# A change to a kernel

A Trainium2 kernel in Tile. Each change is traced through the code before it is run; then its result is given, and at the end why.

## The reference

~~~python
import numpy as np
import jax
import jax.numpy as jnp
def _softmax(x, axis=-1):
    return jax.nn.softmax(x, axis=axis)
def _gelu(x):
    return jax.nn.gelu(x, approximate=True)
def _silu(x):
    return jax.nn.silu(x)
def _sigmoid(x):
    return jax.nn.sigmoid(x)
def _layernorm(x, axis=-1, eps=1e-05):
    m = jnp.mean(x, axis=axis, keepdims=True)
    v = jnp.var(x, axis=axis, keepdims=True)
    return (x - m) / jnp.sqrt(v + eps)
def _scatter_add(tgt, idx, src, axis=0):
    return tgt.at[idx].add(src)
def _segment_sum(src, seg, n):
    return jax.ops.segment_sum(src, seg, n)
kernel_name = 'mk_gnn_resnorm_d1_gnn_r8_5393a1'
def setup_inputs(seed: int=0):
    np.random.seed(seed)
    _w = jnp.asarray
    def _rec_inputs():
        import jax
        import jax.numpy as jnp
        _gk = jax.random.key(seed)
        x = -0.000202 + 1 * jax.random.normal(jax.random.fold_in(_gk, 1), (6250, 128), jnp.float32)
        _s = jax.random.randint(jax.random.fold_in(_gk, 2), (100000,), 0, 6250, jnp.int32)
        _d = jax.random.randint(jax.random.fold_in(_gk, 3), (100000,), 0, 6250, jnp.int32)
        _loop = jnp.arange(6250, dtype=jnp.int32)
        src = jnp.concatenate([_s, _d, _loop])
        dst = jnp.concatenate([_d, _s, _loop])
        _o = jnp.argsort(dst, stable=True)
        src = src[_o]
        dst = dst[_o]
        edge_attr_32 = 0.000196303 + 1.00016 * jax.random.normal(jax.random.fold_in(_gk, 12), (206250, 32), jnp.float32)
        edge_attr_32_n2 = 0.000196303 + 1.00016 * jax.random.normal(jax.random.fold_in(_gk, 13), (206250, 32), jnp.float32)
        edge_weight = jax.random.uniform(jax.random.fold_in(_gk, 14), (206250,), jnp.float32, 0.0, 0.999999)
        return (x, src, dst, edge_attr_32, edge_attr_32_n2, edge_weight)
    x, src, dst, edge_attr_32, edge_attr_32_n2, edge_weight = _rec_inputs()
    def _L0_gnn_setup():
        import jax, jax.numpy as jnp
        import numpy as np
        N_NODES = 6250
        N_EDGES = 100000
        D = 128
        D_RAD = 32
        D_SPH = 32
        NUM_HEADS = 8
        HEAD_DIM = D // NUM_HEADS
        AVG_NUM_NEIGHBORS = 16.0
        key = jax.random.key(seed)
        ks = jax.random.split(key, 17)
        s = lambda fan_in: 1.0 / np.sqrt(fan_in)
        return {'node_feats': jax.random.normal(ks[0], (N_NODES, D), jnp.float32), 'edge_feats': jax.random.normal(ks[1], (N_EDGES, D_RAD), jnp.float32), 'chi_scalar': jax.random.normal(ks[2], (N_EDGES, D_SPH), jnp.float32), 'cutoffs': jax.random.uniform(ks[3], (N_EDGES,), jnp.float32), 'senders': jax.random.randint(ks[4], (N_EDGES,), 0, N_NODES, jnp.int32), 'receivers': jax.random.randint(ks[5], (N_EDGES,), 0, N_NODES, jnp.int32), 'rad_W1': jax.random.normal(ks[6], (D_RAD, D), jnp.float32) * s(D_RAD), 'rad_b1': jnp.zeros((D,), jnp.float32), 'rad_W2': jax.random.normal(ks[7], (D, D), jnp.float32) * s(D), 'rad_b2': jnp.zeros((D,), jnp.float32), 'sph_W1': jax.random.normal(ks[8], (D_SPH, D), jnp.float32) * s(D_SPH), 'sph_b1': jnp.zeros((D,), jnp.float32), 'sph_W2': jax.random.normal(ks[9], (D, D), jnp.float32) * s(D), 'sph_b2': jnp.zeros((D,), jnp.float32), 'Wq': jax.random.normal(ks[10], (D, D), jnp.float32) * s(D), 'Wk': jax.random.normal(ks[11], (D, D), jnp.float32) * s(D), 'Wv': jax.random.normal(ks[12], (D, D), jnp.float32) * s(D)}
    _L0_gnn_all = _L0_gnn_setup()
    _L0_gnn_in = {k: v for k, v in _L0_gnn_all.items() if k in ('rad_W1', 'rad_b1', 'rad_W2', 'rad_b2', 'sph_W1', 'sph_b1', 'sph_W2', 'sph_b2', 'Wq', 'Wk', 'Wv')}
    del _L0_gnn_all
    return {'x': x, 'src': src, 'dst': dst, 'edge_attr_32': edge_attr_32, 'edge_attr_32_n2': edge_attr_32_n2, 'edge_weight': edge_weight, 'L0_gnn_rad_W1': _L0_gnn_in['rad_W1'], 'L0_gnn_rad_b1': _L0_gnn_in['rad_b1'], 'L0_gnn_rad_W2': _L0_gnn_in['rad_W2'], 'L0_gnn_rad_b2': _L0_gnn_in['rad_b2'], 'L0_gnn_sph_W1': _L0_gnn_in['sph_W1'], 'L0_gnn_sph_b1': _L0_gnn_in['sph_b1'], 'L0_gnn_sph_W2': _L0_gnn_in['sph_W2'], 'L0_gnn_sph_b2': _L0_gnn_in['sph_b2'], 'L0_gnn_Wq': _L0_gnn_in['Wq'], 'L0_gnn_Wk': _L0_gnn_in['Wk'], 'L0_gnn_Wv': _L0_gnn_in['Wv']}
def reference(x, src, dst, edge_attr_32, edge_attr_32_n2, edge_weight, L0_gnn_rad_W1, L0_gnn_rad_b1, L0_gnn_rad_W2, L0_gnn_rad_b2, L0_gnn_sph_W1, L0_gnn_sph_b1, L0_gnn_sph_W2, L0_gnn_sph_b2, L0_gnn_Wq, L0_gnn_Wk, L0_gnn_Wv):
    import jax
    import jax.numpy as jnp
    def _L0_gnn_ref(node_feats, edge_feats, chi_scalar, cutoffs, senders, receivers, rad_W1, rad_b1, rad_W2, rad_b2, sph_W1, sph_b1, sph_W2, sph_b2, Wq, Wk, Wv):
        import jax, jax.numpy as jnp
        import numpy as np
        N_NODES = 6250
        N_EDGES = 100000
        D = 128
        D_RAD = 32
        D_SPH = 32
        NUM_HEADS = 8
        HEAD_DIM = D // NUM_HEADS
        AVG_NUM_NEIGHBORS = 16.0
        n_nodes = node_feats.shape[0]
        w_ij = jax.nn.silu(edge_feats @ rad_W1 + rad_b1) @ rad_W2 + rad_b2
        w_ij = w_ij + (jax.nn.silu(chi_scalar @ sph_W1 + sph_b1) @ sph_W2 + sph_b2)
        w_ij = w_ij.reshape(-1, NUM_HEADS, HEAD_DIM)
        q_i = (node_feats @ Wq).reshape(-1, NUM_HEADS, HEAD_DIM)[receivers]
        k_j = (node_feats @ Wk).reshape(-1, NUM_HEADS, HEAD_DIM)[senders]
        alpha = (q_i * w_ij * k_j).sum(axis=-1) / jnp.sqrt(jnp.float32(HEAD_DIM))
        alpha = alpha * cutoffs[:, None]
        v_j = (node_feats @ Wv)[senders].reshape(-1, NUM_HEADS, HEAD_DIM)
        out = jax.ops.segment_sum(alpha[..., None] * v_j, receivers, num_segments=n_nodes) / AVG_NUM_NEIGHBORS
        return out.reshape(-1, NUM_HEADS * HEAD_DIM)
    x = _layernorm(x + _L0_gnn_ref(x, edge_attr_32, edge_attr_32_n2, edge_weight, src, dst, L0_gnn_rad_W1, L0_gnn_rad_b1, L0_gnn_rad_W2, L0_gnn_rad_b2, L0_gnn_sph_W1, L0_gnn_sph_b1, L0_gnn_sph_W2, L0_gnn_sph_b2, L0_gnn_Wq, L0_gnn_Wk, L0_gnn_Wv), axis=-1)
    return x
_drawn_inputs = setup_inputs
def setup_inputs(seed=0):
    import zlib
    import numpy as np
    out = dict(_drawn_inputs(seed))
    spreads = {'L0_gnn_rad_b1': (0.0, 0.646),
     'L0_gnn_rad_b2': (0.0, 0.392),
     'L0_gnn_sph_b1': (0.0, 0.578),
     'L0_gnn_sph_b2': (0.0, 0.361)}
    factors = {}
    for name, (base, spread) in spreads.items():
        noise = np.random.default_rng([zlib.crc32(name.encode()), seed]).standard_normal(out[name].shape)
        drawn = base * np.exp(spread * noise) if base else spread * noise
        out[name] = jnp.asarray(drawn.astype(out[name].dtype))
    for name, factor in factors.items():
        out[name] = (out[name] * factor).astype(out[name].dtype)
    return out
~~~

## The kernel

This version passes the check below. Parts that the changes do not touch are left out, as marked.

~~~python
import math
from contextlib import ExitStack
import numpy as np
import concourse.bass as bass
import concourse.tile as tile
from concourse import mybir
from concourse.bass import ds
from concourse.masks import make_identity
from concourse._compat import with_exitstack
F32 = mybir.dt.float32
BF16 = mybir.dt.bfloat16
U8 = mybir.dt.uint8
I32 = mybir.dt.int32
AF = mybir.ActivationFunctionType
OP = mybir.AluOpType
AX = mybir.AxisListType
PSUM = bass.MemoryType.PSUM
DRAM = bass.MemoryType.DRAM
SP = mybir.EngineType.SP
ACT = mybir.EngineType.Activation
WAIT = mybir.DependencyInfo(mybir.DependencyClass.Sync, mybir.DependencyReason.DATA)
P = 128
N = 6250
D = 128
# ... lines 25 to 27 left out
E = 206250
GT = 16
QT = 4
NQ = GT // QT
NG = math.ceil(E / (P * GT))
NT = NG * GT
EG = P * GT
EQ = P * QT
QUADS = math.ceil(E / EQ)
NB = math.ceil(N / P)
NBC = 7
ROWS = (NB + 1) * P
W = 32
LB = 4
# ... lines 42 to 55 stand in the diff
NEIGHBORS = 16.0
EPS = 1e-5
SCALE = 1.0 / (math.sqrt(HD) * NEIGHBORS)
@with_exitstack
def gnn_kernel(ctx, tc, x, src, dst, weight, edges, rad_W1, rad_b1, rad_W2, rad_b2,
               sph_W1, sph_b1, sph_W2, sph_b2, Wq, Wk, Wv, out):
    nc = tc.nc
    const = ctx.enter_context(tc.tile_pool(name="const", bufs=1))
    dram = ctx.enter_context(tc.tile_pool(name="dram", bufs=1, space=DRAM))
    kv_tab = dram.tile([NB * P, 2 * D], F32, name="kv_tab")
    rel_lin = dram.tile([NT, P], BF16, name="rel_lin")
# ... lines 67 to 69 left out
    dst_i = const.tile([P, NT], I32, name="dst_i")
    src_i = const.tile([P, NT], I32, name="src_i")
    src_x = const.tile([P, math.ceil(XQ / NQ) * GT], I32, name="src_x")
    at_i = const.tile([ROW_TILES, P], I32, name="at_i")
    scale = const.tile([P, NT], F32, name="scale")
# ... lines 75 to 83 left out
    row = const.tile([P, 1], F32, name="row")
# ... lines 85 to 88 left out
    gb_i = const.tile([1, NG], I32, name="gb_i")
    off = const.tile([P, NG, NQ], F32, name="off")
    rowq = const.tile([P, NG], F32, name="rowq")
    rowp = const.tile([P, NG], F32, name="rowp")
    gb = const.tile([P, NG], F32, name="gb")
    step = const.tile([P, NG - 1], F32, name="step")
    ends = const.tile([P, 8], F32, name="ends")
    general = const.tile([1, 1], I32, name="general")
    gp = ctx.enter_context(tc.tile_pool(name="group", bufs=2))
    ep = ctx.enter_context(tc.tile_pool(name="edge", bufs=2))
    aux = ctx.enter_context(tc.tile_pool(name="aux", bufs=1, space=PSUM))
    side = aux.tile([P, QT * P], F32, name="side")
    colp, rowwp = side[:, :P], side[:, P:P + 1]
    alphas = side[:, 2 * P:2 * P + QT * HEADS].rearrange("p (t h) -> p t h", h=HEADS)
    def quad_of(name, bufs, width=D):
        return ep.tile([P, QT, width], F32, name=name, bufs=bufs)
    def gather(o, table, index):
        return nc.gpsimd.indirect_dma_start(
            out=o, out_offset=None, in_=table,
            in_offset=bass.IndirectOffsetOnAxis(ap=index, axis=0))
    order = [g * NQ + j for g in range(NG) for j in (0, 2, 1, 3) if g * NQ + j < QUADS]
    row_at = [ROW_FIRST + (n + 1) * (ROW_LAST - ROW_FIRST) // ROW_TILES for n in range(ROW_TILES)]
# ... lines 111 to 130 stand in the diff
    def gathers(q, marks=()):
        kv = quad_of("kv", RING, 2 * D)
        for t in range(QT - 1 if q in row_quads else QT):
            o = gather(kv[:, t, :], kv_tab, src_i[:, q * QT + t:q * QT + t + 1])
            if marks:
                tc.add_manual_dep(o.ins, marks[t].ins.name, WAIT, reason="no gather ahead of TensorE")
# ... lines 137 to 176 stand in the diff
        return [(slice(0, QT - 1), kv_of[q][:, :QT - 1, :]), (slice(QT - 1, QT), row_of[q])]
    def load_feats(g, mark=None):
        feats_of[g] = gp.tile([P, EG // 2], F32, name="feats", bufs=3)
        o = nc.sync.dma_start(feats_of[g], edges[g])
        if mark is not None:
# ... lines 182 to 189 stand in the diff
    def pick(g):
        n = quads_in(g)
        pick_of[g] = gp.tile([P, NQ, W], F32, name="pick")
        nc.vector.tensor_tensor(
            pick_of[g][:, :n, :], colp[:, None, :W].to_broadcast([P, n, W]),
            off[:, g, :n, None].to_broadcast([P, n, W]), op=OP.is_equal)
    def turn_q(g, pt):
        n = quads_in(g)
        o = nc.tensor.matmul(pt[:, :n * W], x_of[g], pick_of[g][:, :n, :], start=True, stop=True)
        for m in made:
            tc.declare_no_dep(o.ins, m.ins, reason="VectorE has read it")
        xT_of[g] = gp.tile([P, P], F32, name="xT")
        return lambda: nc.scalar.activation(xT_of[g][:, :n * W], pt[:, :n * W], AF.Copy)
    def make_q(g, pt):
        n = quads_in(g) * W
        nc.tensor.matmul(pt[:n, :D], xT_of[g][:, :n], wq, start=True, stop=True)
        q_of[g] = gp.tile([P, D], F32, name="q")
        return lambda: nc.scalar.activation(q_of[g][:n, :], pt[:n, :D], AF.Copy)
    def one_hots_T(g):
        hotT_of[g] = gp.tile([P, EQ], F32, name="hotT")
        nc.vector.tensor_tensor(hotT_of[g], relb_of[g], rowwp.to_broadcast([P, EQ]),
                                op=OP.is_equal)
    def one_hots(g):
        hot_of[g] = gp.tile([P, GT, W], F32, name="hot", bufs=3)
        nc.vector.tensor_tensor(
            hot_of[g], rel[:, g * GT:(g + 1) * GT, None].to_broadcast([P, GT, W]),
            colp[:, None, :W].to_broadcast([P, GT, W]), op=OP.is_equal)
    def rows_from(table, at):
# ... lines 218 to 225 stand in the diff
            tc.add_manual_dep(o.ins, mark.ins.name, WAIT, reason="one signal of TensorE a quad")
    manual = ctx.enter_context(ExitStack())
    manual.enter_context(tc.manual_schedule())
    nc.sync.dma_start(src_x, src[:, :math.ceil(XQ / NQ) * GT])
    nc.scalar.dma_start(wkv[:, :D], Wk)
    nc.scalar.dma_start(wkv[:, D:], Wv)
    nc.scalar.dma_start(wq, Wq)
    make_identity(nc, ident)
    nc.gpsimd.iota(col, pattern=[[1, P]], base=0, channel_multiplier=0,
                   allow_small_or_imprecise_dtypes=True)
    nc.gpsimd.iota(row, pattern=[[1, 1]], base=0, channel_multiplier=1,
                   allow_small_or_imprecise_dtypes=True)
    nc.vector.memset(ones, 1.0)
    nc.vector.memset(eps, EPS)
# ... lines 240 to 243 left out
    with tc.tile_pool(name="nodes", bufs=1) as nodes, \
            tc.tile_pool(name="nodes_ps", bufs=2, space=PSUM) as nps:
        chunks = [(c, min(QT, NB - c)) for c in range(0, NB, QT)]
        quads_x = order[:XQ]
# ... lines 248 to 251 left out
        for i, w in enumerate((rad_W1, sph_W1, rad_W1, sph_W1)):
            smalls.append((w1[i * R:(i + 1) * R, :], w))
        def load_nodes(k):
            c, n = chunks[k]
            xs = ep.tile([P, EQ], F32, name="act", bufs=8).rearrange("p (t d) -> p t d", d=D)
            xs_of[k] = xs
            full = min(n, N // P - c)
# ... lines 259 to 261 left out
            if full < n:
                nc.vector.memset(xs[:, full, :], 0.0)
                nc.sync.dma_start(xs[:N - (c + full) * P, full, :], x[(c + full) * P:, :])
# ... lines 265 to 268 left out
        def turn(k, n):
            pt = nps.tile([P, QT, P], F32, name="pt", bufs=3)
            for i in range(n):
                nc.tensor.transpose(pt[:, i, :], xs_of[k][:, i, :], ident)
            xT_of[k] = nodes.tile([P, QT, P], F32, name="xT", bufs=4)
            nc.scalar.activation(xT_of[k][:, :n, :], pt[:, :n, :], AF.Copy)
        def k_and_v(k, n):
            kvs = quad_of("kv", RING, 2 * D)
            for h in range(0, n, 2):
                m = min(2, n - h)
                pk = nps.tile([P, 2, 2 * D], F32, name="pk", bufs=3)
# ... lines 280 to 287 left out
        qb = nodes.tile([P, NG, NQ], F32, name="qb")
        relT = nodes.tile([P, math.ceil(NT / P), P], BF16, name="relT")
        df = rel[:1, :NG * NQ]
        b_in = nodes.tile([3, 2, D], F32, name="b_in")
        b_left = nodes.tile([3, D], F32, name="b_left")
        b_part = nodes.tile([3, D], BF16, name="b_part")
        b_all = nodes.tile([3, D], F32, name="b_all")
        b_row = nodes.tile([3, 3], F32, name="b_row")
        for i, b in enumerate((rad_b2, sph_b2)):
            smalls.append((b_in[:, i, :], b[None, :].to_broadcast([3, D])))
        def bias_rows():
            nc.vector.tensor_tensor(b_left, b_in[:, 0, :], b_in[:, 1, :], op=OP.add)
            for i in range(3):
                nc.vector.tensor_copy(b_part, b_left)
                nc.vector.tensor_scalar(b_row[:, i:i + 1], row[:3], float(i), None, op0=OP.is_equal)
                if i == 0:
                    nc.vector.tensor_scalar(b_all, b_part, b_row[:, 0:1], None, op0=OP.mult)
                else:
                    nc.vector.scalar_tensor_tensor(b_all, b_part, b_row[:, i:i + 1], b_all,
                                                   op0=OP.mult, op1=OP.add)
# ... lines 308 to 310 left out
        rows_f = nodes.tile([P, ROW_TILES], F32, name="rows_f")
        def row_bytes():
            for k, i in enumerate(row_at):
                c = order[i] * QT + QT - 1
                nc.vector.tensor_scalar(rows_f[:, k:k + 1], src_i[:, c:c + 1],
                                        float(ROW_BYTES), None, op0=OP.mult)
        def turn_rows():
            pt = nps.tile([P, QT, P], F32, name="pt", bufs=3)
            nc.tensor.transpose(pt[:ROW_TILES, 0, :], rows_f, ident)
            nc.vector.tensor_copy(at_i, pt[:ROW_TILES, 0, :])
        def firsts():
            nc.vector.tensor_copy(df, dst_i[:1, ::QT])
        def starts():
            pq = nps.tile([P, NG * NQ], F32, name="pb", bufs=1)
            nc.tensor.matmul(pq, ones[:1, :], df, start=True, stop=True)
            nc.vector.tensor_scalar(qb.rearrange("p g j -> p (g j)"), pq, float(N - W), 0.0,
                                    op0=OP.min, op1=OP.max)
        def receivers(part):
            g = slice(part * NG // 4, (part + 1) * NG // 4)
# ... lines 330 to 335 left out
        def tables():
            nc.vector.tensor_scalar(gb, qb[:, :, 0], float(N - P), None, op0=OP.min)
            nc.vector.tensor_scalar(gb_i, gb[:1], float(D * 4), None, op0=OP.mult)
            load_x(0)
            for j in range(NQ):
                b = slice(j * W, (j + 1) * W)
                nc.vector.tensor_scalar(roww[b, :], row[b, :], float(j * W), None, op0=OP.subtract)
                nc.vector.tensor_tensor(rowq[b], qb[b, :, j], gb[b], op=OP.subtract)
            nc.vector.tensor_scalar(rowq, rowq, roww, None, op0=OP.add)
            nc.vector.tensor_tensor(off, gb[:, :, None].to_broadcast([P, NG, NQ]), qb, op=OP.subtract)
            nc.vector.tensor_scalar(off, off, row, None, op0=OP.add)
            nc.vector.tensor_copy(rowwp, roww)
            nc.vector.tensor_copy(colp, col)
        def steps():
            nc.vector.tensor_tensor(step, gb[:, 1:], gb[:, :NG - 1], op=OP.subtract)
            nc.vector.tensor_scalar(rowp[:, 1:], step, -1.0, row, op0=OP.mult, op1=OP.add)
            nc.vector.memset(rowp[:, :1], -1.0)
        def turn_rel(t):
            n = min(P, NT - t)
            pt = nps.tile([P, QT, P], F32, name="pt", bufs=3)
# ... lines 356 to 369 left out
        def first_q(f):
            q0.append(nps.tile([P, NG * NQ], F32, name="pb", bufs=1)[:, :P])
            f(0, q0[-1])()
        n = len(chunks)
        beside.update({n + 1: [lambda: pick(0)], n + 2: [lambda: first_q(turn_q), lambda: one_hots_T(0)],
                       n + 3: [lambda: one_hots(0)], n + 4: [lambda: first_q(make_q)], n + 5: [bias_rows],
                       n + 6: [row_bytes], n + 7: [turn_rows]})
        for part in range(1, 4):
            beside.setdefault(7 + part, []).append(lambda part=part: receivers(part))
        for q in quads_x:
            gather_x(q)
        warm = nps.tile([P, NG * NQ], F32, name="pb", bufs=1)
        for _ in range(12):
# ... lines 383 to 390 left out
        for i, (k, n) in enumerate(work):
# ... lines 392 to 396 left out
            if i >= len(chunks):
                kv_of[k[0]] = kvs
                a = (i - len(chunks)) * 5 // 4
                for t in range(a * P + P, min(((i - len(chunks) + 1) * 5 // 4 + 1) * P, NT), P):
                    turn_rel(t)
                for f in beside.get(i, []):
                    f()
                continue
            store(k, kvs)
            if k + 8 < len(chunks):
                load_nodes(k + 8)
            if k == 4:
                nc.sync.dma_start(src_i, src)
# ... lines 410 to 416 stand in the diff
            gathers(q)
# ... lines 418 to 424 stand in the diff
            act_of[q, i] = pp.tile([P, EQ], F32, name="ph", bufs=2)
            return nc.tensor.matmul(act_of[q, i], w1[r0:r0 + R, :],
                                    feats_of[g][r0:r0 + R, c0:c0 + EQ], start=True, stop=True)
        def q_at_edges(q):
            g, j = divmod(q, NQ)
            b = slice(j * W, (j + 1) * W)
            pq_of[q] = pp.tile([P, EQ], F32, name="pq", bufs=2).rearrange("p (t d) -> p t d", d=D)
            made.clear()
            for t in range(QT):
                o = nc.tensor.matmul(pq_of[q][:, t, :], hotT_of[g][b, t * P:(t + 1) * P],
                                     q_of[g][b, :], start=True, stop=True)
                made.append(o)
            return o
        def after(o, mark, reason="one signal of TensorE a quad"):
            tc.add_manual_dep(o.ins, mark.ins.name, WAIT, reason=reason)
        def behind(o, marks, k):
            if marks:
                after(o, marks[k], "a signal of TensorE behind the quad's own")
        def first_layers(q):
            return [hidden_of(q, i) for i in range(2)][-1]
        def silus(q, mark, marks=(), between=None):
            for i in range(2):
                act = ep.tile([P, EQ], F32, name="act", bufs=8)
                o = nc.scalar.activation(act, act_of[q, i], AF.Silu, bias=b1[:, i:i + 1])
                if i == 0:
                    after(o, mark)
                else:
                    behind(o, marks, 0)
                act_of[q, i] = act
                if i == 0 and between:
                    between()
        def weigh(q):
            pw = pp.tile([P, EQ], F32, name="pw", bufs=2)
            nc.tensor.matmul(pw, onesb, brow.rearrange("p t d -> p (t d)"), start=True, stop=False)
            pw = pw_of[q] = pw.rearrange("p (t d) -> p t d", d=D)
            marks = []
            for t in range(QT):
                for i in range(2):
                    o = nc.tensor.matmul(pw[:, t, :], act_of[q, i][:, t * P:(t + 1) * P], w2[:, i, :],
                                         start=False, stop=(t == QT - 1 and i == 1))
                    marks.append(o)
            return marks
        def multiply(q, mark=None, t=slice(0, QT)):
# ... lines 468 to 472 left out
            for u, kv in kv_parts(q, t):
                o = nc.vector.tensor_tensor(kq_of[q][:, u, :], pq_of[q][:, u, :], kv[:, :, :D],
                                            op=OP.mult)
                if mark is not None:
                    after(o, mark)
        def scores(q, t=slice(0, QT), marks=(), weighted=True):
            n = t.stop - t.start
            m = kq_of[q][:, t, :]
            nc.vector.tensor_tensor(m, pw_of[q][:, t, :], m, op=OP.mult)
            alpha = alphas[:, t, :]
            o = nc.vector.tensor_reduce(alpha, m.rearrange("p t (h e) -> p t h e", e=HD), AX.X, OP.add)
            behind(o, marks, 1)
            if not weighted:
                return alpha
            o = nc.vector.tensor_tensor(
                alpha, alpha,
                scale[:, q * QT + t.start:q * QT + t.stop, None].to_broadcast([P, n, HEADS]),
                op=OP.mult)
            behind(o, marks, 2)
            return alpha
        def messages(q, alpha, t=slice(0, QT), marks=()):
            if t.start == 0:
                msg_of[q] = quad_of("msg", XQ)
            for u, kv in kv_parts(q, t):
                n = u.stop - u.start
                o = nc.vector.tensor_tensor(
                    msg_of[q][:, u, :].rearrange("p t (h e) -> p t h e", e=HD),
                    kv[:, :, D:].rearrange("p t (h e) -> p t h e", e=HD),
                    alpha[:, u.start - t.start:u.stop - t.start, :, None].to_broadcast(
                        [P, n, HEADS, HD]), op=OP.mult)
                behind(o, marks, 3)
        def sum_quads(g, t, j=None):
            if g not in po_of:
                po_of[g] = pp.tile([P, D], F32, name="po")
            for j in range(NQ) if j is None else (j,):
# ... lines 508 to 510 left out
        def wide_one_hots(q):
            t = slice(q * QT, (q + 1) * QT)
            d = gp.tile([P, QT], F32, name="d", bufs=NQ)
# ... lines 514 to 518 left out
        def weigh_wide(q):
            for t in range(QT):
                hot = hot_of[q, "wide"][:, t, :]
                nc.scalar.activation(hot, hot, AF.Identity, scale=scale[:, q * QT + t:q * QT + t + 1],
                                     bias=ends[:, 7:8])
# ... lines 524 to 526 left out
        def place(g):
            to = to_of[g] = gp.tile([P, 2, P], F32, name="to" if g < NG - 2 else f"to_{NG - g}",
                                    bufs=2 if g < NG - 2 else 1)
            if g < NG - 1:
                nc.vector.tensor_scalar(to[:, 0, :], colp, rowq[:, g:g + 1], None, op0=OP.is_equal)
            nc.vector.tensor_scalar(to[:, 1, :], colp, rowp[:, g:g + 1], None, op0=OP.is_equal)
        def part_sums(g):
            n = quads_in(g) * W
            part_of[g] = gp.tile([P, D], F32, name="part")
            nc.scalar.activation(part_of[g][:n, :], po_of[g][:n, :], AF.Copy)
        def sum_group(g):
            n, part, to = quads_in(g) * W, part_of[g], to_of[g]
            ph = pp.tile([P, EQ], F32, name="pq", bufs=2)
            nc.tensor.matmul(ph[:, :D], to[:n, 0, :], part[:n, :], start=True, stop=(g == 0))
            if g:
                nc.tensor.matmul(ph[:, :D], to[:, 1, :], tot_of[g - 1], start=False, stop=True)
            tot_of[g] = gp.tile([P, D], F32, name="tot")
            return lambda: nc.scalar.activation(tot_of[g], ph[:, :D], AF.Copy)
        def first_of(g):
            return max(g - (g - (NG - LB)) % LB, 0)
        def moments(g, total, adder=nc.vector, added=False):
            first = first_of(g)
            if g == first:
                y0_of[g] = (gp.tile([P, LB, D], F32, name="y0"), gp.tile([P, LB, 2], F32, name="mv"))
            y0, mv = y0_of[first]
            k = g - first
            if not added:
                adder.tensor_tensor(y0[:, k, :], total, x_of[g], op=OP.add)
            st = gp.tile([P, 6], F32, name="st")
            nc.vector.bn_stats(st, total if added else y0[:, k, :])
            nc.vector.bn_aggr(mv[:, k, :], st)
        def roots(a, b):
            first = first_of(a)
            sd = gp.tile([P, LB], F32, name="sd")
# ... lines 561 to 586 stand in the diff
            nc.vector.tensor_reduce(lo[:, 0:1], values, AX.X, OP.min)
            nc.vector.tensor_reduce(lo[:, 1:2], values, AX.X, OP.max)
            nc.vector.tensor_scalar(lo[:, 0:1], lo[:, 0:1], float(low), None, op0=OP.is_lt)
            nc.vector.scalar_tensor_tensor(o, lo[:, 1:2], float(high), lo[:, 0:1],
                                           op0=OP.is_gt, op1=OP.add)
        checks = [lambda: outside(ends[:, 0:1], rel, 0, W - 1),
                  lambda: outside(ends[:, 1:2], rowq, 0, P - 1),
                  lambda: outside(ends[:, 2:3], step, 0, P),
                  lambda: outside(ends[:, 3:4], gb[:, :1], 0, 0),
                  lambda: outside(ends[:, 4:5], gb[:, NG - 1:], N - P, N - P)]
        def verdict():
            pe = pp.tile([P, D], F32, name="po")
            nc.tensor.matmul(pe[:1, :8], ones[:, :1], ends, start=True, stop=True)
# ... lines 600 to 609 stand in the diff
        pick(1)
        q_at_edges(order[0])
        silus(order[1], first_layers(order[1]))
        multiply(order[0])
        marks = weigh(order[0])
        mark = marks[-1]
        for g in range(NG - 1):
            for slot, j in enumerate((0, 2, 1, 3)):
                q = g * NQ + j
                i = g * NQ + slot
                turned, past, old = None, mark, marks
                if slot == 0 and g == CHECK + len(checks) + 1:
                    verdict()
                if slot == 0:
                    turned = turn_q(g + 1, pp.tile([P, EQ], F32, name="pq", bufs=2))
                if slot == 1 and 2 <= g:
                    turned = sum_group(g - 2)
                if slot == 2:
                    turned = make_q(g + 1, pp.tile([P, EQ], F32, name="pq", bufs=2))
                if 1 <= g:
                    for t in ((), (0, 1), (2,), (3,))[slot]:
                        mark = sum_quads(g - 1, t)
# ... lines 632 to 642 stand in the diff
                messages(q, scores(q, marks=marks), marks=marks)
                if slot == 0:
                    if g + XL < NG:
                        load_x(g + XL, past)
# ... lines 647 to 667 stand in the diff
                    wide_one_hots(order[slot // 2 - 3])
                if g == NG - 2 and slot == 0:
                    wide_one_hots(order[-1])
                    n = nc.values_load(general, min_val=0, max_val=1)
                    place(g)
                    place(NG - 1)
                if g == NG - 3 and slot in (1, 3):
                    weigh_wide(order[slot // 2 - 3])
                if g == NG - 2 and slot == 1:
                    weigh_wide(order[-1])
                load_rows(i)
        g, (a, b, c) = NG - 1, order[-3:]
        halves = (slice(0, QT // 2), slice(QT // 2, QT))
        first_layers(c)
        mark = q_at_edges(b)
        marks = weigh(b)
        turned = sum_group(g - 2)
        for t in range(QT):
            sum_quads(g - 1, t)
        silus(c, mark, marks)
        sd = roots(g - 3, g - 2)
        turned()
        part_sums(g - 1)
# ... lines 691 to 697 stand in the diff
        turned()
        po_of[g] = pp.tile([P, EQ], F32, name="ph", bufs=2)[:, :D]
        nc.tensor.matmul(po_of[g], ident, x_of[g], start=True, stop=False)
        for t in range(QT):
            sum_wide(a, t)
        nc.tensor.matmul(po_of[g], to_of[g][:, 1, :], tot_of[g - 1], start=False, stop=False)
        messages(b, scores(b, weighted=False))
        for t in range(QT):
            sum_wide(b, t)
        moments(g - 2, tot_of[g - 2], nc.gpsimd)
        multiply(c, mark)
# ... lines 709 to 715 stand in the diff
            for t in range(h.start, h.stop):
                sum_wide(c, t, stop=(t == QT - 1))
        moments(g, po_of[g], added=True)
        sd = roots(g, g + 1)
        rs = gp.tile([P, LB], F32, name="rs")
# ... lines 721 to 726 stand in the diff
    def scatter_add(index, values):
        nc.gpsimd.indirect_dma_start(out=acc, out_offset=bass.IndirectOffsetOnAxis(ap=index, axis=0),
                                     in_=values, in_offset=None, compute_op=OP.add)
    def general_group(g):
        with tc.tile_pool(name="lg", bufs=1) as lg, tc.tile_pool(name="lb", bufs=1) as lb, \
                tc.tile_pool(name="lps", bufs=1, space=PSUM) as pp:
            feats = lg.tile([P, EG // 2], F32, name="feats_l")
            nc.sync.dma_start(feats, edges[ds(g, 1)].rearrange("o p e -> (o p) e"))
            cols = ds(g * GT, GT)
            src_g = lg.tile([P, GT], I32, name="src_g")
            nc.vector.tensor_copy(src_g, src_i[:, cols])
            dst_g = lg.tile([P, GT], I32, name="dst_g")
# ... lines 739 to 742 left out
            nc.vector.tensor_copy(scale_g, scale[:, cols])
            for j in range(NQ):
# ... lines 745 to 750 left out
                px = pp.tile([P, QT, P], F32, name="px_l")
# ... lines 752 to 754 left out
                pq = pp.tile([P, QT, D], F32, name="pq_l")
# ... lines 756 to 758 left out
                r0, c0 = 2 * R * (j // 2), EQ * (j % 2)
                act = lb.tile([P, 2, EQ], F32, name="act_l")
                for i in range(2):
                    ph = pp.tile([P, EQ], F32, name="ph_l")
                    r = slice(r0 + i * R, r0 + (i + 1) * R)
                    nc.tensor.matmul(ph, w1[r, :], feats[r, c0:c0 + EQ], start=True, stop=True)
                    nc.scalar.activation(act[:, i, :], ph, AF.Silu, bias=b1[:, i:i + 1])
                pt = pp.tile([P, EQ], F32, name="pt_l")
# ... lines 767 to 769 left out
                nc.vector.tensor_scalar(wt, pt, bsum, None, op0=OP.add)
                pw = pp.tile([P, QT, D], F32, name="pw_l")
# ... lines 772 to 774 left out
                nc.vector.tensor_tensor(m, qe, kv[:, :, :D], op=OP.mult)
                nc.vector.tensor_tensor(m, m, pw, op=OP.mult)
                alpha = lb.tile([P, QT, HEADS], F32, name="alpha_l")
                nc.vector.tensor_reduce(alpha, m.rearrange("p t (h e) -> p t h e", e=HD), AX.X, OP.add)
                nc.vector.tensor_tensor(
                    alpha, alpha,
                    scale_g[:, j * QT:(j + 1) * QT, None].to_broadcast([P, QT, HEADS]), op=OP.mult)
                msg = xe
                nc.vector.tensor_tensor(
                    msg.rearrange("p t (h e) -> p t h e", e=HD),
                    kv[:, :, D:].rearrange("p t (h e) -> p t h e", e=HD),
                    alpha[:, :, :, None].to_broadcast([P, QT, HEADS, HD]), op=OP.mult)
                for t in range(QT):
                    d = dstf_g[:, j * QT + t:j * QT + t + 1]
                    pd = pp.tile([P, P], F32, name="pd")
# ... lines 790 to 793 left out
                    nc.vector.tensor_tensor(earlier, same, before, op=OP.mult)
                    to = lb.tile([P, 4], F32, name="to")
                    nc.vector.tensor_reduce(to[:, 0:1], earlier, AX.X, OP.max)
                    nc.vector.tensor_tensor(to[:, 1:2], spare, d, op=OP.subtract)
                    nc.vector.tensor_tensor(to[:, 2:3], to[:, 1:2], to[:, 0:1], op=OP.mult)
                    to_i = lb.tile([P, 1], I32, name="to_i")
                    nc.vector.tensor_tensor(to_i, to[:, 2:3], d, op=OP.add)
                    ps = pp.tile([P, D], F32, name="ps_l")
                    nc.tensor.matmul(ps, same, msg[:, t, :], start=True, stop=True)
                    part = lb.tile([P, D], F32, name="part_l")
                    nc.scalar.activation(part, ps, AF.Copy)
                    scatter_add(to_i, part)
    def general_rows(r):
        with tc.tile_pool(name="ln", bufs=1) as lp:
            a = lp.tile([P, D], F32, name="a")
            nc.sync.dma_start(a, acc[ds(r, P), :])
            st = lp.tile([P, 6], F32, name="st_l")
            nc.vector.bn_stats(st, a)
            mv = lp.tile([P, 2], F32, name="mv_l")
            nc.vector.bn_aggr(mv, st)
            sd = lp.tile([P, 1], F32, name="sd_l")
            nc.scalar.activation(sd, mv[:, 1:2], AF.Sqrt, bias=eps)
            rs = lp.tile([P, 1], F32, name="rs_l")
            nc.vector.reciprocal(rs, sd)
            y = lp.tile([P, D], F32, name="y_l")
            nc.vector.tensor_scalar(y, a, mv[:, 0:1], rs, op0=OP.subtract, op1=OP.mult)
            nc.sync.dma_start(out[ds(r, P), :], y)
    with tc.If(n == 0, preferred_fallthrough_block=False) as held:
        pass
    with held.Else():
        before = const.tile([P, P], F32, name="before")
        nc.vector.tensor_scalar(before, col, row, None, op0=OP.is_lt)
        spare = const.tile([P, 1], F32, name="spare")
        nc.vector.tensor_scalar(spare, row, float(NB * P), None, op0=OP.add)
        nc.sync.dma_start(acc[:N, :], x)
        with tc.For_i(0, NG, 1) as g:
            general_group(g)
        with tc.For_i(0, N - P, P) as r:
            general_rows(r)
        general_rows(N - P)
# ... lines 834 to 837 left out
def _features(*both):
    halves = [np.pad(np.asarray(v), ((0, NT * P - E), (0, 0))).reshape(NG, 2, EG // 2, R)
              for v in both]
    return np.stack(halves, axis=2).transpose(0, 1, 2, 4, 3).reshape(NG, P, EG // 2)
def kernel(**inputs):
# ... lines 843 to 854 left out
    for name, v in given.items():
        v = np.ascontiguousarray(v)
        arrays[f"in_{name}"] = v
        args.append(nc.dram_tensor(f"in_{name}", v.shape, mybir.dt.from_np(v.dtype),
                                   kind="ExternalInput").ap())
    out = nc.dram_tensor("out_0", (N, D), F32, kind="ExternalOutput").ap()
# ... lines 861 to 863 left out
~~~

## The check

Each version is built for the chip and then run in the instruction-level simulator with its race detector on. The run must end, and the outputs must be finite and agree with the reference within bounds. A version can fail by a data race, a semaphore race, a deadlock, NaN or inf, wrong values, a read of memory that it has not written, or a refusal by the build. The simulator fills memory that was never written with NaN and refuses most reads of bytes that still belong to an earlier tile. Tile gives a tile its slot at its first write; tiles of one tag take their slots in the order in which the code first writes them, while other ready work may be reordered; a deadlock over slots is found when the kernel is built.

## Change 1, to the kernel above

~~~diff
--- before.py
+++ after.py
@@ -42,14 +42,15 @@
 ROW_BYTES = 2 * D * 4
 XQ = 10
 RING = 16
-ROW_TILES = 42
+ROW_TILES = 52
 ROW_FIRST = 20
 ROW_LAST = 392
 ROW_LEAD = 8
 ROW_UNIT = 32
-ROW_ACT = 48
-ROW_UNIT_ACT = 24
-ROW_SLOT_ACT = 6
+ROW_ACT = 64
+XU = 4
+WRITE_LAG = 3
+MAGIC = float(0x5f3759df)
 ROW_SEMS = 8
 CHECK = 20
 XL = 3
@@ -111,20 +112,18 @@
     row_quads = {order[i] for i in row_at}
     row_of = {}
     row_done = {}
-    act_rows, act_now = [], []
+    rows_left = {SP: [], ACT: []}
     row_sems = [tc.alloc_semaphore(f"rows_{n}") for n in range(ROW_SEMS)]
     row_count = [0] * ROW_SEMS
-    def next_rows(n):
-        for _ in range(min(n, len(act_now))):
-            act_now.pop(0)()
-    def rows_at_end():
-        n = ROW_SLOT_ACT - 2
-        m = min(n, len(act_now))
-        next_rows(m)
-        if not act_now and act_rows:
-            f, e, r = act_rows.pop(0)
-            act_now.extend(f(e, r))
-            next_rows(n - m - 1)
+    def next_rows(engine, n):
+        left = rows_left[engine]
+        while n > 0 and left:
+            row = next(left[0], None)
+            if row is None:
+                left.pop(0)
+                continue
+            row()
+            n -= 1
     r_of = {}
     feats_of, relb_of, act_of, kv_of, hot_of, hotT_of, x_of, q_of, msg_of = ({} for _ in range(9))
     po_of, part_of, to_of, tot_of, xT_of, y0_of, kq_of, pick_of, pq_of, pw_of = ({} for _ in range(10))
@@ -137,40 +136,36 @@
         kv_of[q] = kv
     def load_rows(i):
         k = next((k for k in range(ROW_TILES) if i <= row_at[k] - ROW_LEAD), None)
-        start = len(order) if k is None else (row_at[k - 1] if k else ROW_FIRST) - ROW_LEAD + 1
-        if i < start:
-            return rows_at_end() if k is None else None
+        start = None if k is None else (row_at[k - 1] if k else ROW_FIRST) - ROW_LEAD + 1
+        if k is None or i < start:
+            return
         q = order[row_at[k]]
-        n = P - ROW_ACT
-        slots, units = row_at[k] - ROW_LEAD + 1 - start, math.ceil(n / ROW_UNIT)
-        a, b = ((j * units + slots - 1) // slots for j in (i - start, i - start + 1))
+        slots = row_at[k] - ROW_LEAD + 1 - start
         table = kv_tab.bitcast(U8).rearrange("(o n) b -> o (n b)", o=1)
-        def registers(e, m, engine):
-            return nc.values_load_multi_w_load_instructions(
-                at_i[k:k + 1, e:e + m], engines=(engine,), min_val=0,
-                max_val=(N - 1) * ROW_BYTES, skip_runtime_bounds_check_because="senders are nodes")[1]
-        def one_row(engine, p, r):
-            return engine.dma_start(row_of[q][p:p + 1, 0, :].bitcast(U8), table[:, ds(r, ROW_BYTES)])
-        def rows_of_act(first, m):
-            rows = registers(first, m, ACT)
-            for p in range(m):
-                yield lambda p=p: signalled(one_row(nc.scalar, first + p, rows[p]))
+        def rows_by(engine, name, a, b):
+            for e in range(a, b, ROW_UNIT):
+                m = min(ROW_UNIT, b - e)
+                rows = nc.values_load_multi_w_load_instructions(
+                    at_i[k:k + 1, e:e + m], engines=(name,), min_val=0,
+                    max_val=(N - 1) * ROW_BYTES,
+                    skip_runtime_bounds_check_because="senders are nodes")[1]
+                for p, r in zip(range(e, e + m), rows):
+                    yield lambda p=p, r=r: signalled(engine.dma_start(
+                        row_of[q][p:p + 1, 0, :].bitcast(U8), table[:, ds(r, ROW_BYTES)]))
         def signalled(o):
             tc.no_tile_sem_insts.add(o.ins.name)
             tc.add_to_no_dep_group(f"rows_{q}", o.ins)
             o.then_inc(row_sems[k % ROW_SEMS], 16)
             row_count[k % ROW_SEMS] += 16
             row_done[q] = row_sems[k % ROW_SEMS], row_count[k % ROW_SEMS]
+        n = P - ROW_ACT
         if i == start:
             row_of[q] = quad_of("wide", 3, P)[:, :2, :].rearrange("p t d -> p (t d)")[:, None, :]
-        for e in range(a * ROW_UNIT, min(min(b, units) * ROW_UNIT, n), ROW_UNIT):
-            m = min(ROW_UNIT, n - e)
-            rows = registers(e, m, SP)
-            for p in range(m):
-                signalled(one_row(nc.sync, e + p, rows[p]))
-        if i == start:
-            act_rows.extend((rows_of_act, e, min(ROW_UNIT_ACT, P - e)) for e in range(n, P, ROW_UNIT_ACT))
-        rows_at_end()
+            rows_left[SP].append(rows_by(nc.sync, SP, 0, n))
+            rows_left[ACT].append(rows_by(nc.scalar, ACT, n, P))
+        for engine, m in ((SP, n), (ACT, ROW_ACT)):
+            a, b = (math.ceil(m * j / slots) for j in (i - start, i - start + 1))
+            next_rows(engine, b - a)
     def kv_parts(q, t):
         if q not in row_quads:
             return [(t, kv_of[q][:, t, :])]
@@ -182,8 +177,8 @@
             tc.add_manual_dep(o.ins, mark.ins.name, WAIT, reason="one signal of TensorE a quad")
     def quads_in(g):
         return min(NQ, QUADS - g * NQ)
-    def load_rel(g):
-        relb_of[g] = gp.tile([P, EQ], BF16, name="relb")
+    def load_rel(g, pool, bufs):
+        relb_of[g] = pool.tile([P, EQ], BF16, name="relb", bufs=bufs)
         r = rel_lin[g * GT:(g + 1) * GT, :].rearrange("(j t) e -> j (t e)", j=NQ)
         nc.sync.dma_start(relb_of[g], r[:, None, :].to_broadcast([NQ, W, EQ]))
     made = []
@@ -218,8 +213,12 @@
         return table.bitcast(U8).rearrange("n b -> (n b)")[ds(at, P * D * 4)].rearrange(
             "(p b) -> p b", p=P)
     def load_x(g, mark=None):
-        r_of[g] = nc.values_load(gb_i[:1, g:g + 1], engines=(SP,), min_val=0, max_val=(N - P) * D * 4,
-                                 skip_runtime_bounds_check_because="the table is clamped to it")
+        if g not in r_of:
+            n = min(XU, NG - g)
+            rows = nc.values_load_multi_w_load_instructions(
+                gb_i[:1, g:g + n], engines=(SP,), min_val=0, max_val=(N - P) * D * 4,
+                skip_runtime_bounds_check_because="the table is clamped to it")[1]
+            r_of.update(zip(range(g, g + n), rows))
         x_of[g] = gp.tile([P, D], F32, name="x", bufs=XL + 4)
         o = nc.sync.dma_start(x_of[g].bitcast(U8), rows_from(x, r_of[g]))
         if mark is not None:
@@ -410,7 +409,7 @@
             for f in beside.get(k, []):
                 f()
             if i == len(chunks) - 1:
-                load_rel(0)
+                load_rel(0, gp, 1)
                 load_feats(0)
                 nc.sync.dma_start(scale, weight)
         for q in order[XQ:AHEAD]:
@@ -418,7 +417,7 @@
         nc.vector.tensor_tensor(bsum, b2[:, 0:1], b2[:, 1:2], op=OP.add)
         store_rel(1, math.ceil(NT / P))
         nc.vector.tensor_scalar(scale, scale, SCALE, None, op0=OP.mult)
-    with tc.tile_pool(name="ps", bufs=1, space=PSUM) as pp:
+    with tc.tile_pool(name="ps", bufs=1, space=PSUM) as pp, tc.tile_pool(name="loop", bufs=1) as lp:
         def hidden_of(q, i):
             g, j = divmod(q, NQ)
             r0, c0 = 2 * R * (j // 2) + i * R, EQ * (j % 2)
@@ -561,26 +560,46 @@
             nc.scalar.activation(sd[:, :b - a], y0_of[first][1][:, a - first:b - first, 1], AF.Sqrt,
                                  bias=eps)
             return sd
+        def shifts(a, b, rs):
+            first, n = first_of(a), b - a
+            shift = gp.tile([P, LB], F32, name="shift")
+            nc.vector.scalar_tensor_tensor(shift[:, :n], y0_of[first][1][:, a - first:b - first, 0],
+                                           -1.0, rs[:, :n], op0=OP.mult, op1=OP.mult)
+            return shift
+        def scaled(g, rs, shift, slot):
+            y = y0_of[first_of(g)][0][:, g - first_of(g), :]
+            nc.scalar.activation(y, y, AF.Identity, scale=rs, bias=shift)
+            written.append((g, y, slot))
         def normalize(a, b, sd):
-            first, n = first_of(a), b - a
-            y0, mv = y0_of[first]
             rs = gp.tile([P, LB], F32, name="rs")
-            nc.vector.reciprocal(rs[:, :n], sd[:, :n])
-            shift = gp.tile([P, LB], F32, name="shift")
-            nc.vector.scalar_tensor_tensor(shift[:, :n], mv[:, a - first:b - first, 0], -1.0, rs[:, :n],
-                                           op0=OP.mult, op1=OP.mult)
+            nc.vector.reciprocal(rs[:, :b - a], sd[:, :b - a])
+            shift = shifts(a, b, rs)
             for g in range(a, b):
-                y = y0[:, g - first, :]
-                nc.scalar.activation(y, y, AF.Identity, scale=rs[:, g - a:g - a + 1],
-                                     bias=shift[:, g - a:g - a + 1])
-                written.append((g, y))
+                scaled(g, rs[:, g - a:g - a + 1], shift[:, g - a:g - a + 1], 0)
+        def inverse_roots(a, b):
+            n = b - a
+            v = gp.tile([P, LB], F32, name="v")[:, :n]
+            nc.vector.tensor_scalar(v, y0_of[a][1][:, :n, 1], EPS, None, op0=OP.add)
+            rs = gp.tile([P, LB], F32, name="rs")
+            r = rs[:, :n]
+            nc.vector.tensor_scalar(r.bitcast(I32), v.bitcast(I32), -0.5, MAGIC, op0=OP.mult, op1=OP.add)
+            h = gp.tile([P, LB], F32, name="h")[:, :n]
+            for _ in range(3):
+                nc.vector.tensor_tensor(h, r, r, op=OP.mult)
+                nc.vector.scalar_tensor_tensor(h, h, -0.5, v, op0=OP.mult, op1=OP.mult)
+                nc.vector.scalar_tensor_tensor(r, h, 1.5, r, op0=OP.add, op1=OP.mult)
+            shift = shifts(a, b, rs)
+            for g in range(a, b):
+                ready.append((g, rs[:, g - a:g - a + 1], shift[:, g - a:g - a + 1]))
         def statistics(g):
             moments(g, tot_of[g])
             if g < NG - LB and first_of(g + 1) > g:
-                normalize(first_of(g), g + 1, roots(first_of(g), g + 1))
-        def write_rows(n=1):
+                inverse_roots(first_of(g), g + 1)
+        def write_rows(n=1, slot=None):
             for _ in range(min(n, len(written))):
-                g, y = written.pop(0)
+                if slot is not None and slot < written[0][2] + WRITE_LAG:
+                    return
+                g, y, _ = written.pop(0)
                 nc.sync.dma_start(rows_from(out, r_of.pop(g)), y.bitcast(U8))
         def outside(o, values, low, high):
             lo = gp.tile([values.shape[0], 2], F32, name="lo", bufs=2)
@@ -600,10 +619,11 @@
             found = gp.tile([1, 1], F32, name="found")
             nc.vector.tensor_reduce(found, pe[:1, :8], AX.X, OP.add)
             nc.vector.tensor_scalar(general, found, 0.0, None, op0=OP.is_gt)
-        written = []
+        written, ready = [], []
         load_feats(1)
-        load_rel(1)
+        load_rel(1, lp, 4)
         load_feats(2)
+        load_rel(2, lp, 4)
         for g in range(1, XL):
             load_x(g)
         silus(order[0], first_layers(order[0]))
@@ -632,11 +652,14 @@
                 first_layers(order[i + 2])
                 mark = q_at_edges(order[i + 1])
                 marks = weigh(order[i + 1])
-                silus(order[i + 2], mark, marks, lambda: next_rows(2))
-                if turned:
-                    turned()
-                if 1 <= g and slot == 3:
-                    part_sums(g - 1)
+                def copies():
+                    if turned:
+                        turned()
+                    if 1 <= g and slot == 3:
+                        part_sums(g - 1)
+                silus(order[i + 2], mark, marks, copies)
+                if ready:
+                    scaled(*ready.pop(0), i)
                 if i + AHEAD < len(order):
                     gathers(order[i + AHEAD], old[-QT:])
                 multiply(order[i + 1], mark)
@@ -647,21 +670,21 @@
                 if slot == 2:
                     if g + 3 < NG:
                         load_feats(g + 3, past)
-                    if g + 2 < NG:
-                        load_rel(g + 2)
+                if slot == 3 and g + 3 < NG:
+                    load_rel(g + 3, lp, 4)
+                if slot == 0 and 1 <= g:
+                    one_hots(g)
                 if slot == 1:
                     one_hots_T(g + 1)
                     if g + 2 < NG:
                         pick(g + 2)
-                    if 1 <= g:
-                        place(g - 1)
-                write_rows()
+                if slot == 2 and 1 <= g:
+                    place(g - 1)
+                write_rows(1, i)
                 if slot == (3 if g < NG - 2 else 2):
                     if 2 <= g:
                         statistics(g - 2)
                 if slot == 3:
-                    if g + 1 < NG - 1:
-                        one_hots(g + 1)
                     if CHECK <= g < CHECK + len(checks):
                         checks[g - CHECK]()
                 if g == NG - 3 and slot in (0, 2):
@@ -691,7 +714,7 @@
         messages(a, scores(a, weighted=False))
         multiply(b, mark)
         normalize(g - 3, g - 2, sd)
-        write_rows()
+        write_rows(len(written))
         mark = q_at_edges(c)
         turned = sum_group(g - 1)
         marks = weigh(c)
@@ -709,7 +732,7 @@
         moments(g - 1, tot_of[g - 1], nc.gpsimd)
         sd = roots(g - 2, g)
         normalize(g - 2, g, sd)
-        write_rows(2)
+        write_rows(len(written))
         alpha = scores(c, weighted=False)
         for h in halves:
             messages(c, alpha[:, h], h)
@@ -721,6 +744,7 @@
         nc.vector.reciprocal(rs[:, 0:1], sd[:, 0:1])
         ys, mv = y0_of[first_of(g)]
         y = ys[:, LB - 1, :]
+        assert not written and not ready
         nc.vector.tensor_scalar(y, po_of[g], mv[:, LB - 1, 0:1], rs[:, 0:1], op0=OP.subtract, op1=OP.mult)
         nc.sync.dma_start(out[N - P:, :], y)
     manual.close()
~~~

### Trace

1. Hunks in order.
- Constants: ROW_TILES 42→52, ROW_ACT 48→64; new XU, WRITE_LAG, MAGIC.
- `next_rows(engine, n)` over `rows_left[SP]` and `rows_left[ACT]` replaces the ACT-only lists.
- `load_rows`: generators per engine, registers held across slots; tag "wide", `row_sems`, `at_i`.
- `load_rel`: pool and bufs arguments; group 0 in `gp` (bufs 1), later groups in a new pool "loop" (bufs 4).
- `load_x`: four registers per load.
- `normalize` split; `inverse_roots` on VectorE; `ready`, `written` with a slot; `write_rows` with a lag.
- Loop: ACT copies move between the two SiLUs; `load_rel`, `one_hots`, `place` move; flushes at the end; an assert.

2. Numbers. NG = ceil(206250/2048) = 101, QUADS = 403, `order` has 403 entries. `row_at[n] = 20 + (n+1)*372//52`: 27, 34, 41, ..., 377, 384, 392. Spacing is 7 or 8.

3. Do the row windows issue exactly 128 rows? For k=0, `start` = 20−8+1 = 13, last i = 19, slots = 7. For k≥1 start = `row_at[k-1]`−7, slots = the spacing. Per engine `ceil(64*j/slots)` runs 0, 10, 19, 28, 37, 46, 55, 64: 64 rows in total. After 64 the generator sits at its end; at the next window `next(left[0], None)` gives None, it is popped, and `continue` takes the new one without spending n. Every window drains, k=51 included (i=377..384).

4. Do the deferred lambdas bind the right tile? `rows_by` and `signalled` close over k, q and table of the call with `i == start`, and that call is its own frame; p and r are default arguments. `row_of[q]` is made before the generators are appended. They refer to the right tile.

5. Semaphores. Each tile adds 128×16 = 2048 to `row_sems[k % 8]`; four of the semaphores see seven tiles, 14336. The last row is traced at `row_at[k]-8`, while `multiply` of that quad comes at i = `row_at[k]-1`, so `row_done[q]` holds the full total by then (its wait is in left-out lines). Can increments of tile k+8 meet the wait of tile k? Tag "wide" has 3 slots, so tile k+3 cannot be written until tile k's readers finish, and those follow the wait. Not reachable. Mixing SP and ACT is harmless because the wait asks for the whole count, the only value the Trainium skill's DMA page trusts.

6. "wide" slots. Tile k lives from `row_at[k-1]-7` to `messages` at `row_at[k]`. Tile k+3 starts at `row_at[k+2]-7`, about seven slots after tile k's last read. The wide one-hots at i = 392, 394, 396, if they share the tag, would replace tiles 49, 50, 51, last read at 377, 384 and 392. There is no cycle.

7. `at_i` now has 52 rows and `rows_f` 52 columns; `pt[:ROW_TILES, 0, :]` fits 128 partitions. Values reach 6249×1024, below 2^24, so the fp32 route is exact.

8. Registers on SP. 32 row offsets are held while `r_of` lives. `load_x(4)` at g=1 loads 4..7, `load_x(8)` at g=5 loads 8..11. Group 1 is written at i=31, group 4 at i=34. At g=5 groups 1..11 are live (11); at g=9, 5..15 (11). The peak is about 43, against 32 plus about 9 before. The Trainium skill does not give the register count; the growth is two, and this remains a small doubt. ACT holds 32, fewer than SP already held. The last `load_x(100)` has n = min(4, 1) = 1, inside `gb_i`.

9. `load_rel`. Group 0 is written and read by `one_hots_T(0)` as before. Groups 1 and 2 come before the loop; g=0 slot 3 loads 3, g=2 slot 3 loads 5 into group 1's slot, which `one_hots_T(1)` read at g=0 slot 1. g=97 loads 100, read at g=99 slot 1. "loop" takes 4×1024 B after "nodes" has closed, and that pool held more (xT alone 4×2 KiB); `gp` loses 1 KiB and gains a few small tiles. Space holds.

10. `one_hots(g)` at slot 0 covers 1..99, as before. `sum_quads(g-1, ...)` in iteration g reads group g−1, produced an iteration earlier. With bufs=3, hot(g) takes hot(g−3)'s slot, last read in iteration g−2. `place(g-1)` at slot 2 feeds `sum_group(g-1)` at iteration g+1 slot 1; its two slots free hot on time: `to(g-3)` was read at iteration g−1 slot 1. Group 98 is placed at g=99 slot 2 and used after the loop.

11. Correction of wording in step 10: the slot that frees is that of tag "to", not "hot"; the conclusion stands.

12. ACT order: SiLU 0, `turned`, `part_sums`, SiLU 1. `turned` waits only on matmuls issued before `first_layers`; `part_sums(g-1)` at slot 3 follows `sum_quads(g-1, 3)`. SiLU 1 waits on `marks[0]`, which needs activations of the previous slot. Could TensorE need SiLU 1 before reaching these? `weigh(order[i+1])` uses `act_of` of quad i+1, made a slot earlier. No loop of waits.

13. Newton root. v = var + EPS is positive. For v = 1 the bits are 1065353216; ×−0.5 + 1597463007 = 1064786399. VectorE converts integers to fp32, rounding here to about 64 units, negligible beside the seed's 3.4 % error. `h = r*r`, `h*-0.5*v`, `(h+1.5)*r`: errors near 2e-3, 5e-6, then fp32 rounding. The I32 views sit on 4-byte SBUF tiles; integer input to and integer output from `tensor_scalar` with float constants already occur (`rows_f`, `gb_i`). Only `[:, :n]` is written, and only that is read.

14. Batches: `first_of` gives {0}, {1..4}, ..., {93..96}, {97..100}. Batch 1..4: `inverse_roots(1, 5)` at g=6 slot 3, `scaled` at i=28..31, stores at 31..34. The "y0" slot is reused by batch 9 at g=11 slot 3. "rs" and "shift" are read until i=31, and reused two batches later. Safe.

15. Tail. `statistics(96)` runs at i=395; `scaled` at 396..399; one store at 399; three are left. `normalize(97, 98)` adds one and `write_rows(len(written))` clears four. `normalize(98, 100)` adds two, cleared. `ready` is empty, so the assert holds. Stores stay FIFO on SP, preserving the order of overlapping rows of `out`.

16. Weighing. No fault was reached. The riskiest new access is the row DMAs that ACT and SP issue slots after their register loads; the per-window totals `ceil(m * j / slots)` ending at 64 and the per-call closures close it. What remains is the SP register count and the unseen wait in `multiply`. The forecast is a pass.

Verdict before the run: it passes the check (chance of passing: 82 in 100).

### Result

The version passed the check.

## Why change 1 passed

A near version produced NaN or inf:

~~~text
output 0 (6250, 128): relative error nan (under 2e-2 is asked for); farthest at (6085, 0): nan for -0.7876849174499512; 4736 of 800000 elements are not finite
~~~

From that version to this one:

~~~diff
--- before.py
+++ after.py
@@ -715,5 +715,5 @@
         multiply(b, mark)
         normalize(g - 3, g - 2, sd)
-        write_rows()
+        write_rows(len(written))
         mark = q_at_edges(c)
         turned = sum_group(g - 1)
@@ -733,5 +733,5 @@
         sd = roots(g - 2, g)
         normalize(g - 2, g, sd)
-        write_rows(2)
+        write_rows(len(written))
         alpha = scores(c, weighted=False)
         for h in halves:
@@ -745,4 +745,5 @@
         ys, mv = y0_of[first_of(g)]
         y = ys[:, LB - 1, :]
+        assert not written and not ready
         nc.vector.tensor_scalar(y, po_of[g], mv[:, LB - 1, 0:1], rs[:, 0:1], op0=OP.subtract, op1=OP.mult)
         nc.sync.dma_start(out[N - P:, :], y)
~~~

The easiest place to break was the tail flush. Before the change, `normalize` for groups 93 to 96 filled `written` at i = 395, and `write_rows()` at 396 to 399 emptied it, so one store and then two sufficed afterwards. Now `inverse_roots` only fills `ready`. `scaled` runs at 396 to 399, and `slot < written[0][2] + WRITE_LAG` lets only group 93 out, at 399. Groups 94, 95 and 96 remain.

`write_rows(len(written))` stores 94 to 97 after `normalize(g - 3, g - 2, sd)`, then 98 and 99 after `normalize(g - 2, g, sd)`.

The near version stored 94, then 95 and 96, and left 97, 98 and 99 in the list. Its message fits: group 100 covers rows from N - P = 6122, the report names row 6085, and 6085 to 6121 is 37 rows, times 128 = 4736 elements, exactly the count of non-finite ones. That group 96's window ends at row 6084 is inferred from this count. By the stated check, never-written memory holds NaN.

The rule comes from the code: every entry appended to `written` needs a store. The assert checks this at build time.

On a chip. No chip run of this version is shown, and a pass in the simulator leaves that open.

The trace in hindsight. The forecast was right. Step 15 decided it: three left, four cleared, then two, with `ready` empty.

Step 15 is false in "Stores stay FIFO on SP, preserving the order of overlapping rows". The Trainium skill's DMA page says that completion is not FIFO per issuing engine and that DMAs on one queue are not ordered without a semaphore wait. The pass shows only that the detector reported no race here.

Step 8's count holds. Before, SP loaded and spent each unit of row offsets inside one `load_rows` call, which follows `write_rows()` in the slot, so at most nine entries of `r_of` were live beside the 32. Now the 32 can be live beside eleven, a growth of two. The build settles the register doubt. Step 5's wait in `multiply` rested on left-out lines.

To carry over. When a change delays work through a queue or adds a lag, count the entries still queued when the loop ends and check that the fixed-count flushes after it still empty the queue.
